# A change to a kernel

A Trainium2 kernel in raw Bass for eight cores. Each change is traced through the code before it is run; then its result is given, and at the end why.

## The inputs

From the reference program:

~~~python
kernel_name = 'mk_decoder_postln_d1_seqx_r4_a499a9'
~~~

The reference program's inputs, by name, type and shape, before any split over the cores:

~~~text
x: float32 [16, 256, 512]
ctx_2048: float32 [16, 256, 512]
L0_attn_Wqg: float32 [512, 3072]
L0_attn_Wkv: float32 [512, 3072]
L0_attn_Wo: float32 [2048, 512]
L0_attn_ls_iaw: float32 [16]
L0_attn_ls_hws: float32 [16]
L0_xattn_gamma: float32 []
L0_ffn_gate_up_packed: int32 [2816, 64]
L0_ffn_gate_up_scales: float16 [4, 2816]
L0_ffn_down_packed: int32 [512, 176]
L0_ffn_down_scales: float16 [11, 512]
~~~

## The kernel

This version passes the check below. Parts that the changes do not touch are left out, as marked.

~~~python
from contextlib import ExitStack
import numpy as np
import concourse.bass as bass
from concourse import mybir
P = 128
ALU = mybir.AluOpType
ACT = mybir.ActivationFunctionType
AXX = mybir.AxisListType.X
F32 = mybir.dt.float32
F16 = mybir.dt.float16
U16 = mybir.dt.uint16
I32 = mybir.dt.int32
# ... lines 13 to 45 left out
def attention_phase(nc, mem, xs, ident, ident16, x, w_qg, w_kv, w_o, ls_iaw, ls_hws, fw):
    B, T, D = x.shape
    H = ls_iaw.shape[0]
    DV = w_o.shape[0] // H
    DK = w_qg.shape[1] // H - DV
# ... lines 51 to 173 left out
    S = len(ORDER)
    OPENS = [all(g != k for g, _ in ORDER[:i]) for i, (k, _) in enumerate(ORDER)]
# ... lines 176 to 193 left out
    ALL_STAGES = [x for part in SPLITS for x in part]
    STAGE_NO = {x: n for n, x in enumerate(ALL_STAGES)}
    def stages_of(s, parts, of):
        all_ = SPLITS[s + 1] if s + 1 < len(SPLITS) else []
        return [(STAGE_NO[x], x) for i in parts
# ... lines 199 to 211 left out
    def sync(sp, asides):
        def load_x(b):
            sp.dma_start(xs[:, b], x[b].rearrange("(t p) d -> p t d", p=P)).then_inc(s_xin[b], 16)
        def load_weights(first, last):
            for n, (kind, i, kt, m) in list(enumerate(ALL_STAGES))[first:last]:
                if n >= FIRST:
                    sp.wait_ge(s_wlo, n - (FIRST if n < FIRST + STAGES else STAGES) + 1)
# ... lines 219 to 223 left out
                sp.dma_start(dst, src).then_inc(s_stage[slot_of(n)], 16)
# ... lines 225 to 227 left out
        sp.dma_start(ls[:, 0:H], ls_iaw.rearrange("(a h) -> a h", a=1)).then_inc(s_ls, 16)
        sp.dma_start(ls[:, H:2 * H], ls_hws.rearrange("(a h) -> a h", a=1)).then_inc(s_ls, 16)
        load_weights(4, FIRST)
        load_x(1)
        fw.load_scales(sp)
        at = FIRST
        for s, aside in enumerate(asides):
            last = min(sum(len(part) for part in SPLITS[:s + 1]) + STAGES - 1, len(ALL_STAGES))
# ... lines 236 to 239 left out
    def tensor(pe):
# ... lines 241 to 245 left out
        def project_first(kt):
            pe.wait_ge(s_wlo, STAGE_NO["w", 0, kt, 1] + 1)
            for kind in range(3):
                for t in range(TT):
                    if kt == 0 and kind == 0:
                        pe.wait_ge(s_xT, t + 1)
                    for n, (a, c) in enumerate(PASSES):
# ... lines 253 to 280 left out
        def transpose_qk(s, t, out):
# ... lines 282 to 289 left out
            for part in range(2):
                for c in range(QK // P):
                    j = part * (QK // P) + c
                    ins = nc.tensor.transpose(tr16[:, j * P:(j + 1) * P], qk_n[:, t, part, c * P:(c + 1) * P],
                                              ident16[:])
            ins.then_inc(s_tqk, 1)
        def scores(a, pair):
# ... lines 297 to 299 left out
            for jt in range(TT):
                for n, (kp, qp) in enumerate(PASSES):
                    for e in range(2):
                        rows = slice(e * DK, (e + 1) * DK)
                        ins = nc.tensor.matmul(sim[e][:, jt * T:(jt + 1) * T],
                                               qkT[rows, kp, 2 + pair, jt * P:(jt + 1) * P],
                                               qkT[rows, qp, pair, :], start=(n == 0), stop=(n == 2))
# ... lines 307 to 323 left out
        def transpose_o(u, t, attend, bank_used):
# ... lines 325 to 334 left out
            for part in range(2):
                for h in range(HG):
                    j = part * HG + h
                    ins = nc.tensor.transpose(tr16[:, j * P:(j + 1) * P], o_n[:, t, part, h * DV:(h + 1) * DV],
                                              ident16[:])
            ins.then_inc(s_tro, 1)
        def project_out(u, gap):
# ... lines 342 to 348 left out
            for t in range(TT):
                for h in range(HG):
                    for n, (op, wp) in enumerate(PASSES):
# ... lines 352 to 442 left out
    def scalar(act):
        def split_weights(s, parts, of=4):
            for n, (kind, i, kt, m) in stages_of(s, parts, of):
# ... lines 446 to 471 left out
        def attention(a, pair, gap=no_gap):
# ... lines 473 to 636 left out
    def vector(dve):
        def split_weights(s, parts, of=4):
            for n, (kind, i, kt, m) in stages_of(s, parts, of):
# ... lines 640 to 665 left out
        def norm(s, j):
            heads, t = (2 * HG if j < 2 else HG), j % 2
            dve.wait_ge(s_rno, 4 * s + j + 1)
            rows = raw[:, t, :]
            scale = rno[:, j, 0:heads].unsqueeze(2).broadcast_to([P, heads, 512 // heads])
            if j >= 2:
                rows = first[1][t][:] if s == 0 else rows
                nc.vector.tensor_tensor(v_n[:, s % 2, t, :].rearrange("p (h c) -> p h c", h=heads),
                                        rows.rearrange("p (h c) -> p h c", h=heads), scale, ALU.mult).then_inc(s_nat, 1)
                return
            nc.vector.tensor_tensor(rows.rearrange("p (h c) -> p h c", h=heads),
                                    rows.rearrange("p (h c) -> p h c", h=heads), scale, ALU.mult).then_inc(s_nrm, 1)
            dve.wait_ge(s_nrm, 2 * s + j + 1)
            nc.vector.tensor_copy(qk_n[:, t, HI, :], rows).then_inc(s_nhi, 1)
            dve.wait_ge(s_nhi, 2 * s + j + 1)
            nc.vector.tensor_tensor(qk_n[:, t, LO, :], rows, qk_n[:, t, HI, :], ALU.subtract).then_inc(s_nat, 1)
# ... lines 682 to 891 left out
    phase.S, phase.TT, phase.z_all = S, TT, TT * RESIDUALS[S]
# ... lines 893 to 895 left out
class FfnWeights:
# ... lines 897 to 902 left out
    def __init__(self, nc, mem, ident16, gate_up_packed, gate_up_scales, down_packed, down_scales):
        KT, HALF, words = gate_up_packed.shape
        J, _, down_words = down_packed.shape
        I, D = 2 * words, 4 * down_words
# ... lines 907 to 910 left out
        self.KT, self.J, self.I, self.D = KT, J, I, D
# ... lines 912 to 936 left out
    def load_scales(self, sp):
        sp.dma_start(self.gu_sc, self.gate_up_scales).then_inc(self.s_sld, 16)
    def load_gate_up(self, sp):
        for half in range(2):
            sp.dma_start(self.gu_pk[half * P // 2:(half + 1) * P // 2], self.gate_up_packed.rearrange("g b c -> b g c")
                         ).then_inc(self.s_gpk, 16)
    def load_down(self, sp):
        for half in range(2):
            sp.dma_start(self.dn_pk[half * P // 2:(half + 1) * P // 2], self.down_packed.rearrange("j b c -> b j c")
                         ).then_inc(self.s_dpk, 16)
        sp.dma_start(self.dn_scale, self.down_scales.rearrange("(a j) o -> a j o", a=1).broadcast_to([P, self.J, self.D])
                     ).then_inc(self.s_dsc, 16)
    def transpose_scales(self, pe, bank):
        pe.wait_ge(self.s_sld, 16)
        KT, J = self.KT, self.J
# ... lines 952 to 964 left out
    def make_shifts(self):
        for half in range(2):
            rows = slice(half * P // 2, (half + 1) * P // 2)
            for byte in range(2):
                ins = self.nc.vector.memset(self.to_low[rows, byte:byte + 1], 8 * byte + 4 * half)
        ins.then_inc(self.s_shift, 1)
    def digits(self, chunk):
        kind, a, b = self.CHUNKS[chunk]
        if kind == "gu":
            value = self.w_gu[:, b, a, :]
            return value, [(b, self.gu_words[:, a, :], value)]
        value = self.w_dn[:, HI, a:b, :]
        rows = value.rearrange("p j (e c) -> p j e c", e=2)
        return value.rearrange("p j o -> p (j o)"), [(e, self.dn_words[:, a:b, :], rows[:, :, e, :]) for e in range(2)]
    def decode(self, eng, chunk, stage):
        nc = self.nc
        value, parts = self.digits(chunk)
        size = value.shape[1]
        t = chunk - self.GU_CHUNKS
        if stage == self.DIGITS:
            if chunk == 0:
                eng.wait_ge(self.s_shift, 1)
                eng.wait_ge(self.s_gpk, 32)
            if t == 0:
                eng.wait_ge(self.s_dpk, 32)
            for byte, words, rows in parts:
                ins = nc.vector.tensor_scalar(rows.bitcast(U16), words, self.to_low[:, byte:byte + 1], 0xF,
                                              ALU.logical_shift_right, ALU.bitwise_and)
            ins.then_inc(self.s_raw, 1)
        elif stage == self.BITS:
            eng.wait_ge(self.s_raw, chunk + 1)
            nc.vector.tensor_scalar(value.bitcast(U16), value.bitcast(U16), 512.0, 28672.0, ALU.mult,
                                    ALU.add).then_inc(self.s_bits, 1)
        elif stage == self.VALUE:
            eng.wait_ge(self.s_bits, chunk + 1)
            nc.vector.tensor_scalar(value.bitcast(U16), value.bitcast(U16), 0x8E00, None,
                                    ALU.bitwise_and).then_inc(self.s_val, 1)
        elif stage == self.SCALE:
            _, a, b = self.CHUNKS[chunk]
            eng.wait_ge(self.s_val, chunk + 1)
            if t == 0:
                eng.wait_ge(self.s_dsc, 16)
            after(eng, self.s_dlo, t - 1)
            nc.vector.scalar_tensor_tensor(out=self.dn_prod[:, t % 2, 0:size], in0=value, scalar=self.DS,
                                           in1=self.dn_scale[:, a:b, :].rearrange("p j o -> p (j o)"), op0=ALU.mult,
                                           op1=ALU.mult).then_inc(self.s_prod, 1)
        elif stage == self.HIGH:
            eng.wait_ge(self.s_prod, t + 1)
            nc.scalar.activation(value, self.dn_prod[:, t % 2, 0:size], ACT.Copy).then_inc(self.s_dhi, 1)
        else:
            _, a, b = self.CHUNKS[chunk]
            eng.wait_ge(self.s_dhi, t + 1)
            nc.gpsimd.tensor_tensor(self.w_dn[:, LO, a:b, :].rearrange("p j o -> p (j o)"),
                                    self.dn_prod[:, t % 2, 0:size], value, ALU.subtract).then_inc(self.s_dlo, 1)
def cross_phase(nc, mem, xs, ident, fw, before, ctx_in, gamma):
    UNITS, _, L = ctx_in.shape
    DQ = 32
    HU = P // DQ
    LT = L // P
    HALF = P // 2
    KS = 3 * DQ
    SCALE = float(DQ) ** -0.5
    LN_EPS = 1e-5
    SLOTS = HU * LT
    T_AT = 13
    W_AT = T_AT + 4
    LTS = 2
    TILES = HU * LTS
    W_RING = 2 * LTS
    PAIR = 2 * LT
    TT = xs.shape[2]
    assert L == 512 and UNITS == 4
    def sb(name, shape, dt=F32):
        return mem.sb("c_" + name, shape, dt)
    def sem(name):
        return mem.sem("c_" + name)
    def sems(name, count=2):
        return [sem(f"{name}{u}") for u in range(count)]
    def loaded(sems, u):
        return sems[u % 2], 16 * (u // 2 + 1)
    cx = mem.view("ctx", [P, 2, L])
    c_parts = mem.view("ctx", [P, 2, 2, L], F16, at=4096)
    x_parts = [mem.view("scores", [P, 2, 2, L], F16, at=12288)] * 2 + [mem.view("x_parts", [P, 2, 2, L], F16)] * 2
    val = mem.view("x_parts", [P, L], at=4096)
    wsum = mem.view("x_parts", [P, L], at=6144)
    attn = mem.view("x_parts", [P, L])
    wide = mem.view("x_parts", [P, LT, HU, DQ], at=2048)
    wide_flat = mem.view("x_parts", [P, LT, P], at=2048)
    stk_x = [mem.view("raw", [P, HU, L], F16), mem.view("qk", [P, HU, L], F16),
# ... lines 1054 to 1060 stand in the diff
    w_hi = mem.view("v", [P, W_RING, L], F16)
    w_lo = mem.view("v", [P, W_RING, L], F16, at=4096)
    wgt = mem.view("scores", [P, 2, LT, L])
    mx = sb("mx", [P, 2, SLOTS])
    m16 = sb("m16", [PAIR, 2, P], F16)
    pick = sb("pick", [P, HU])
    inverse = sb("inverse", [P, LT, HU])
    small = sb("small", [P, 13])
    neg_half, gam, vre, rst = (small[:, i:i + 1] for i in range(4))
    held = small[:, 4:5]
    mv, st6 = small[:, 5:7], small[:, 7:13]
    score, scoreT, pv = mem.banks[0:2], mem.banks[2:4], mem.banks[4:6]
    inv, tr = mem.banks[6], mem.banks[7]
    positions = inv[:, 0:LT * HU].rearrange("p (l h) -> p l h", l=LT)
    tiles = tr[:].rearrange("p (l h d) -> p l h d", l=LT, h=HU)
    s_gam = sem("gamma_loaded")
# ... lines 1077 to 1083 stand in the diff
    s_ctr, s_vT, s_vlo = sem("ctx_transposed"), sem("values_copied"), sem("values_ready")
    s_wlo, s_wd = sem("weights_split"), sem("tile_weighed")
    s_sc, s_mx, s_mtr, s_m16 = (sem(n) for n in ("scores_ready", "maxima_ready", "maxima_transposed", "maxima_rounded"))
    s_scT, s_exp = sem("scoresT_ready"), sem("weights_ready")
    s_pv, s_vc = sem("values_summed"), sem("value_sums_copied")
    s_wsp, s_ri, s_inv = sem("weight_sums_picked"), sem("weight_sums_inverted"), sem("inverses_spread")
    s_wide, s_on = sem("inverses_widened"), sem("attention_ready")
    s_z, s_st, s_mv = sem("residual_added"), sem("row_stats"), sem("row_moments")
    s_vre, s_rst, s_x2 = sem("variance_guarded"), sem("row_rsqrt"), sem("x2_ready")
    ROUNDED_BY_VECTOR = 4
    s_whi = sem("weights_high")
    def has(u):
        return 0 <= u < UNITS
    END_AT = dict(copy0=26, copy1=32, pick=35, invert=35, widen=36, spread=37, attention=39, residual=40,
                  stats=41, moments=42, guard=42, rsqrt=42, norm=45)
    def unit_and(s, i, lag):
        return divmod(SLOTS * s + i - lag, SLOTS)
    def ending(s, i, what):
        u, at = unit_and(s, i, END_AT[what])
        return u if at == 0 and has(u) else None
    def rows_at(s, i, lag):
        u, at = unit_and(s, i, lag)
        return (u, at // PAIR) if at % PAIR == 0 and has(u) else None
    TRANSPOSED, ROUNDED = PAIR + 1, PAIR + 2
    def x_unit(u):
        return xs[:, u // TT, u % TT, :]
    def weights_at(s, i):
        return unit_and(s, i, T_AT)
    def sums_at(s, i):
        return unit_and(s, i, W_AT)
    ON_VECTOR, ON_SCALAR, ON_GPSIMD = range(3)
    DECODE_AT = [{}, {}, {}]
    ENGINE = {fw.HIGH: ON_SCALAR, fw.LOW: ON_GPSIMD}
    for chunk, at in enumerate(DECODE_SLOTS, EARLY_CHUNKS):
        for stage, slot in enumerate(at):
            DECODE_AT[ENGINE.get(stage, ON_VECTOR)].setdefault(slot, []).append((chunk, stage))
    def decode_at(engine, eng, s, i):
        for chunk, stage in DECODE_AT[engine].get(SLOTS * s + i, ()):
            fw.decode(eng, chunk, stage)
    def sync(sp):
        def load_gamma():
            sp.dma_start(gam[:], gamma.rearrange("(p c) -> p c", c=1).broadcast_to([P, 1])).then_inc(s_gam, 16)
        def load_ctx(u):
            if u >= 2:
                sp.wait_ge(s_clo, u - 1)
# ... lines 1129 to 1139 stand in the diff
            if u == 1:
                sp.wait_ge(before.s_tqk, before.TT * before.S)
            stack(u, x_parts[u], s_xhi, s_xlo, stk_x[u], X_ROWS, s_stkx)
        def maxima_row(u, pair):
            sp.wait_ge(s_m16, 2 * u + pair + 1)
            sp.dma_start(stk_x[u][KS:KS + 1, 2 * pair:2 * pair + 2, :].rearrange("o h (a q) -> o (h a) q", q=P),
                         m16[:, pair, :]).then_inc(s_mrow[pair], 16)
        return load_gamma, load_ctx, stack_ctx, stack_x, maxima_row
    def tensor(pe):
        def transpose_ctx(u):
            pe.wait_ge(*loaded(s_cin, u))
            for lt in range(LT):
                at = slice(lt * P, (lt + 1) * P)
                ins = nc.tensor.transpose(tr[:, at], cx[:, u % 2, at], ident[:])
# ... lines 1154 to 1162 stand in the diff
            nc.tensor.matmul(score[j % 2][:], stk_x[u][0:KS, h, qt * P:(qt + 1) * P], stk_c[0:KS, u, h, :],
                             start=True, stop=True).then_inc(s_sc, 1)
        def transpose_maxima(u, pair):
            pe.wait_ge(s_mx, SLOTS * u + PAIR * (pair + 1))
            if u == 0 and pair == 0:
                pe.wait_ge(before.s_ags, 2 * before.S)
            after(pe, s_m16, 2 * u + pair)
            after(pe, s_on, u - 1)
            nc.tensor.transpose(inv[0:PAIR, 0:P], mx[:, u % 2, PAIR * pair:PAIR * (pair + 1)],
                                ident[:]).then_inc(s_mtr, 1)
        def scores_T(u, j):
            h, lt = divmod(j, LT)
            if j % PAIR == 0:
                pe.wait_ge(s_mrow[j // PAIR], 16 * (u + 1))
            if j == 0:
                if u == 0:
                    pe.wait_ge(s_cst, 2)
                    pe.wait_ge(before.s_ags, 2 * before.S)
            after(pe, s_exp, SLOTS * u + j - 1)
            nc.tensor.matmul(scoreT[j % 2][:], stk_c[0:KS + 1, u, h, lt * P:(lt + 1) * P],
                             stk_x[u][0:KS + 1, h, :], start=True, stop=True).then_inc(s_scT, 1)
        def weigh(u, j):
            h, lt = divmod(j, LT)
            first, last = j % PAIR == 0, j % PAIR == PAIR - 1
            if j == 0:
                pe.wait_ge(s_vlo, u + 1)
                if u == 0:
                    pe.wait_ge(before.s_z, before.z_all)
            if first:
                after(pe, s_vc, 2 * (u - 1) + h // 2 + 1)
            bank = pv[h // 2]
            if lt < LTS:
                n = h * LTS + lt
                pe.wait_ge(s_wlo, TILES * u + n + 1)
                hi, lo = w_hi[:, n % W_RING, :], w_lo[:, n % W_RING, :]
                nc.tensor.matmul(bank[:], vT_hi[:, u, lt, h, :], hi, start=first, stop=False)
                nc.tensor.matmul(bank[:], vT_hi[:, u, lt, h, :], lo, start=False, stop=False)
                nc.tensor.matmul(bank[h * DQ:(h + 1) * DQ, :], vT_lo[:, u, lt, h, :], hi, start=False,
                                 stop=False).then_inc(s_wd, 1)
            else:
                pe.wait_ge(s_exp, SLOTS * u + j + 1)
                ins = nc.tensor.matmul(bank[:], vT[:, u, lt - LTS, h, :], wgt[:, h % 2, lt, :], start=first, stop=last)
                ins.then_inc(s_pv if last else s_wd, 1)
        def step(s, slots):
            for i in slots:
                if has(s):
                    scores(s, i)
                t, w = weights_at(s, i), sums_at(s, i)
                if has(t[0]):
                    scores_T(*t)
                if has(w[0]):
                    weigh(*w)
                row = rows_at(s, i, TRANSPOSED)
                if row:
                    transpose_maxima(*row)
                u = ending(s, i, "pick")
                if u is not None:
                    if u == 0:
                        pe.wait_ge(s_pk, 2)
                    pe.wait_ge(s_vc, 2 * (u + 1))
                    after(pe, s_on, u)
                    pe.wait_ge(s_m16, 2 * min(u + 2, UNITS))
                    for lt in range(LT):
                        ins = nc.tensor.matmul(positions[:, lt, :], wsum[:, lt * P:(lt + 1) * P], pick[:], start=True,
                                               stop=True)
                    ins.then_inc(s_wsp, 1)
                u = ending(s, i, "spread")
                if u is not None:
                    pe.wait_ge(s_wide, u + 1)
                    for lt in range(LT):
                        ins = nc.tensor.matmul(inv[:, lt * P:(lt + 1) * P],
                                               wide_flat[:, lt, :], ident[:], start=True, stop=True)
                    ins.then_inc(s_inv, 1)
        return transpose_ctx, step
    def scalar(act):
# ... lines 1238 to 1249 stand in the diff
            if u == 0:
                act.wait_ge(s_cst, 2)
            for h in range(HU):
                at = slice(h * DQ, (h + 1) * DQ)
                nc.scalar.activation(vT_hi[:, u, :, h, at], tiles[:, 0:LTS, h, :], ACT.Copy)
                ins = nc.scalar.activation(vT[:, u, :, h, at], tiles[:, LTS:, h, :], ACT.Copy)
            ins.then_inc(s_vT, 1)
        def exponential(u, j):
            h, lt = divmod(j, LT)
            if j % PAIR == PAIR - 1:
                after(act, s_pv, 2 * u + j // PAIR)
            else:
                after(act, s_wd, (PAIR - 1) * (2 * u + j // PAIR - 1) + j % PAIR + 1)
            act.wait_ge(s_scT, SLOTS * u + j + 1)
            if lt < LTS:
                n = h * LTS + lt
                if u < ROUNDED_BY_VECTOR:
                    nc.scalar.activation(w_hi[:, n % W_RING, :], scoreT[j % 2][:], ACT.Exp, scale=SCALE)
            nc.scalar.activation(wgt[:, h % 2, lt, :], scoreT[j % 2][:], ACT.Exp, scale=SCALE).then_inc(s_exp, 1)
        def step(s, slots):
            for i in slots:
                t = weights_at(s, i)
                if has(t[0]):
                    exponential(*t)
                row = rows_at(s, i, ROUNDED)
                if row:
                    u, pair = row
                    after(act, s_mrow[pair], 16 * u)
                    act.wait_ge(s_mtr, 2 * u + pair + 1)
                    nc.scalar.activation(m16[:, pair, :], inv[0:PAIR, 0:P], ACT.Copy).then_inc(s_m16, 1)
                if SLOTS * s + i in X_AT:
                    x_high(UNITS - TT + X_AT.index(SLOTS * s + i))
                for pair in range(2):
                    u = ending(s, i, f"copy{pair}")
                    if u is not None:
                        act.wait_ge(s_pv, 2 * u + pair + 1)
                        after(act, s_on, u)
                        after(act, s_wsp, u)
                        mine = slice(pair * HALF, (pair + 1) * HALF)
                        others = slice((1 - pair) * HALF, (2 - pair) * HALF)
                        nc.scalar.activation(val[mine, :], pv[pair][mine, :], ACT.Copy)
                        nc.scalar.activation(wsum[others, :], pv[pair][others, :], ACT.Copy).then_inc(s_vc, 1)
                u = ending(s, i, "widen")
                if u is not None:
# ... lines 1294 to 1300 stand in the diff
        return ctx_high, x_high, copy_values, step
    def gpsimd(pool):
        for h in range(HU):
            for q in range(HU):
                if q != h:
                    for v in (vT, vT_hi):
                        nc.gpsimd.memset(v[:, :, :, h, q * DQ:(q + 1) * DQ], 1.0 if q == (h + HU // 2) % HU else 0.0)
        nc.gpsimd.memset(neg_half[:], -0.5).then_inc(s_cst, 1)
        pool.wait_ge(s_cst, 1)
        nc.gpsimd.memset(stk_c[KS:KS + 1, :, :, :], 1.0).then_inc(s_cst, 1)
        pool.wait_ge(s_cst, 2)
        nc.gpsimd.memset(pick[:], 0.0).then_inc(s_pkz, 1)
        pool.wait_ge(s_pkz, 1)
        for n, base in enumerate((HALF, -HALF)):
            if n:
                pool.wait_ge(s_pk, n)
            nc.gpsimd.affine_select(out=pick[:], in_=pick[:], compare_op=ALU.not_equal, fill=1.0, base=base,
                                    pattern=[[-DQ, HU]], channel_multiplier=1).then_inc(s_pk, 1)
        def ctx_low(u):
            pool.wait_ge(s_chi, u + 1)
            nc.gpsimd.tensor_tensor(c_parts[:, u % 2, LO, :], cx[:, u % 2, :], c_parts[:, u % 2, HI, :],
                                    ALU.subtract).then_inc(s_clo, 1)
        def x_low(u):
            pool.wait_ge(s_xhi, u + 1)
            nc.gpsimd.tensor_tensor(x_parts[u][:, u % 2, LO, :], x_unit(u), x_parts[u][:, u % 2, HI, :],
                                    ALU.subtract).then_inc(s_xlo, 1)
        def weights_low(u, j):
            h, lt = divmod(j, LT)
            n = h * LTS + lt
            pool.wait_ge(s_exp, SLOTS * u + j + 1)
            if u >= ROUNDED_BY_VECTOR:
                pool.wait_ge(s_whi, HU * LTS * (u - ROUNDED_BY_VECTOR) + n + 1)
            nc.gpsimd.tensor_tensor(w_lo[:, n % W_RING, :], wgt[:, h % 2, lt, :], w_hi[:, n % W_RING, :],
                                    ALU.subtract).then_inc(s_wlo, 1)
        def step(s, slots):
            for i in slots:
                u, j = weights_at(s, i)
                if has(u) and j % LT < LTS:
                    weights_low(u, j)
                if SLOTS * s + i in X_AT:
                    x_low(UNITS - TT + X_AT.index(SLOTS * s + i))
                u = ending(s, i, "rsqrt")
                if u is not None:
                    pool.wait_ge(s_vre, u + 1)
                    nc.gpsimd.tensor_tensor(rst[:], vre[:], neg_half[:], ALU.pow).then_inc(s_rst, 1)
                decode_at(ON_GPSIMD, pool, s, i)
        return ctx_low, x_low, step
    def vector(dve):
        def values_low(u):
            dve.wait_ge(s_vT, u + 1)
            for h in range(HU):
                ins = nc.vector.tensor_tensor(vT_lo[:, u, :, h, :], tiles[:, 0:LTS, h, :],
                                              vT_hi[:, u, :, h, h * DQ:(h + 1) * DQ], ALU.subtract)
            ins.then_inc(s_vlo, 1)
        def maximum(u, j):
            if j == 0:
                after(dve, s_mtr, 2 * (u - 1))
            dve.wait_ge(s_sc, SLOTS * u + j + 1)
            nc.vector.tensor_reduce(mx[:, u % 2, j:j + 1], score[j % 2][:], AXX, ALU.max,
                                    negate=True).then_inc(s_mx, 1)
        def weights_high(u, j):
            h, lt = divmod(j, LT)
            dve.wait_ge(s_exp, SLOTS * u + j + 1)
            nc.vector.tensor_copy(w_hi[:, (h * LTS + lt) % W_RING, :], wgt[:, h % 2, lt, :]).then_inc(s_whi, 1)
        def end_unit(f, what):
            x = x_unit(f)
            if what == "invert":
                dve.wait_ge(s_wsp, f + 1)
                after(dve, s_wide, f)
                nc.vector.reciprocal(inverse[:], positions).then_inc(s_ri, 1)
            elif what == "attention":
                dve.wait_ge(s_inv, f + 1)
                nc.vector.tensor_tensor(attn[:], val[:], inv[:], ALU.mult).then_inc(s_on, 1)
            elif what == "residual":
                if f == 0:
                    dve.wait_ge(s_gam, 16)
                dve.wait_ge(s_on, f + 1)
                nc.vector.scalar_tensor_tensor(out=x, in0=attn[:], scalar=gam[:, 0:1], in1=x, op0=ALU.mult,
                                               op1=ALU.add).then_inc(s_z, 1)
            elif what == "stats":
# ... lines 1381 to 1392 left out
        def step(s, slots):
            for i in slots:
# ... lines 1395 to 1397 left out
                if has(u) and u >= ROUNDED_BY_VECTOR and j % LT < LTS:
# ... lines 1399 to 1405 left out
    phase.SLOTS, phase.UNITS = SLOTS, UNITS
    phase.EXPS_END = SLOTS * UNITS + T_AT
    phase.ALL = SLOTS * (UNITS - 1) + END_AT["norm"] + 1
# ... lines 1409 to 1411 left out
def ffn_phase(nc, mem, xs, ident, fw, before, out):
    B, TT_B, D = xs.shape[1:]
    TT = B * TT_B
    TB = TT_B * P
    J, KT = fw.J, fw.KT
# ... lines 1417 to 1430 left out
    part = [mem.view("wo", [P, 2, 2, TB], at=2 * J * D), mem.view("stage", [P, 2, 2, TB], at=2 * 4 * fw.CHUNK)]
# ... lines 1432 to 1460 left out
    DOWN_IN_SLOTS = {g: [(n, t) for t in range(TT_B)] for n, g in enumerate(DOWN_SLOTS)}
# ... lines 1462 to 1467 left out
    downs = {x: n + 1 for n, x in enumerate(DOWN)}
# ... lines 1469 to 1471 left out
    def unit_at(g):
        return [u for u, at in enumerate(TRANSPOSE_AT) if at == g]
    def sync(sp):
        for t in range(TT):
            sp.wait_ge(s_out, t + 1)
            sp.dma_start(out.rearrange("(t p) d -> t p d", p=P)[t], z[:, t, :]).then_inc(s_sto, 16)
        sp.wait_ge(s_sto, 16 * TT)
    def tensor(pe):
# ... lines 1480 to 1486 left out
        def group_sums(n, p):
            b, j = divmod(n, J)
            h, m = p // 2, PAIRS * n + p
            if n == 0 and p == 0:
                pe.wait_ge(fw.s_val, fw.GU_CHUNKS)
                pe.wait_ge(before.s_mx, before.SLOTS * before.UNITS)
# ... lines 1493 to 1495 left out
            if m == WIDE + 2:
                pe.wait_ge(before.s_exp, before.SLOTS * before.UNITS)
            elif m == BLOCK + 2:
                pe.wait_ge(before.s_on, before.UNITS)
# ... lines 1500 to 1510 left out
        def down(n, t):
# ... lines 1512 to 1515 left out
            for c, (hp, wp) in enumerate(PASSES):
# ... lines 1517 to 1519 left out
        def slot(g):
# ... lines 1521 to 1527 left out
            if g == DOWN_SLOTS[0]:
                pe.wait_ge(fw.s_val, len(fw.CHUNKS))
                pe.wait_ge(fw.s_dlo, fw.DN_CHUNKS)
                pe.wait_ge(before.s_vc, 2 * before.UNITS)
# ... lines 1532 to 1542 left out
    def scalar(act):
# ... lines 1544 to 1547 left out
        def scale_even(n, p):
# ... lines 1549 to 1552 left out
            nc.scalar.activation(part[n % 2][:, h, p % 2, :], z_bank(m)[:, 0:TB], ACT.Copy,
# ... lines 1554 to 1596 left out
    def gpsimd(pool):
        def add_halves(n, h):
# ... lines 1599 to 1601 left out
            nc.gpsimd.tensor_tensor(gu[:, n % GU, h, :], part[n % 2][:, h, 0, :], part[n % 2][:, h, 1, :],
# ... lines 1603 to 1615 left out
        def slot(g):
            for h, lag in enumerate(ADD_LAGS):
# ... lines 1618 to 1639 left out
    def vector(dve):
# ... lines 1641 to 1646 left out
        def scale_odd(n, p):
# ... lines 1648 to 1651 left out
            half = part[n % 2][:, h, p % 2, :]
# ... lines 1653 to 1732 left out
def decoder_layer(nc, x, ctx, w_qg, w_kv, w_o, ls_iaw, ls_hws, gamma, gate_up_packed, gate_up_scales, down_packed,
                  down_scales, out):
    B, T, D = x.shape
    TT = T // P
    UNITS = B * TT
    with ExitStack() as stack:
# ... lines 1739 to 1746 left out
        S = attention.S
# ... lines 1748 to 1767 left out
        def _(sp):
            load_gamma, load_ctx, stack_ctx, stack_x, maxima_row = cross.sync(sp)
            asides = [lambda: (load_ctx(0), load_ctx(1)), load_gamma, lambda: stack_ctx(0),
                      lambda: (load_ctx(2), stack_ctx(1)), lambda: load_ctx(3), lambda: stack_ctx(2), lambda: stack_ctx(3)]
            attention.sync(sp, asides)
            sp.wait_ge(attention.s_wlo, attention.stages)
            fw.load_gate_up(sp)
# ... lines 1775 to 1782 left out
            sp.wait_ge(attention.s_x1, UNITS)
            fw.load_down(sp)
            for u in range(2, UNITS):
                maxima_row(u, 0)
                maxima_row(u, 1)
            ffn.sync(sp)
        @block.tensor
        def _(pe):
            attend, attend_last = attention.tensor(pe)
            transpose_ctx, step = cross.tensor(pe)
            for s in range(S):
                u = s - CTX_AT
                if 0 <= u < UNITS:
# ... lines 1796 to 1803 left out
        def _(act):
            attend, attend_last = attention.scalar(act)
            ctx_high, x_high, copy_values, step = cross.scalar(act)
            for s in range(S):
                u = s - CTX_AT
                if 0 <= u < UNITS:
# ... lines 1810 to 1833 left out
        def _(dve):
# ... lines 1835 to 1837 left out
            for s in range(S):
                u = s - CTX_AT
                if 0 <= u < UNITS:
# ... lines 1841 to 1847 left out
NCORES = 8
# ... lines 1849 to 1859 left out
def byte_order(packed):
    rows, words = packed.shape
    places = P // 2
    groups = 4 * words // places
    a = packed.view(np.uint8).reshape(2, rows // 2, groups, places)
    return np.ascontiguousarray(a.transpose(2, 3, 1, 0)).reshape(groups, places, rows).view(packed.dtype)
def kernel(x, ctx_2048, L0_attn_Wqg, L0_attn_Wkv, L0_attn_Wo, L0_attn_ls_iaw, L0_attn_ls_hws, L0_xattn_gamma,
# ... lines 1867 to 1881 left out
    rows = x.shape[0] // NCORES
    nc = bacc.Bacc("TRN2", target_bir_lowering=False, num_devices=1)
    build_program(nc, (rows,) + x.shape[1:], weights)
    maps = [{"in_x": x[c * rows:(c + 1) * rows], "in_ctx": ctx[c * rows:(c + 1) * rows],
# ... lines 1886 to 1888 left out
~~~

## The check

Each version is built for the chip and then run in the instruction-level simulator with its race detector on. The run must end, and the outputs must be finite and agree with the reference within bounds. A version can fail by a data race, a semaphore race, a deadlock, NaN or inf, wrong values, a read of memory that it has not written, or a refusal by the build. The simulator fills memory that was never written with NaN and refuses most reads of bytes that still belong to an earlier tile.

## Change 1, to the kernel above

~~~diff
--- before.py
+++ after.py
@@ -1054,7 +1054,7 @@
              mem.view("gate", [P, HU, L], F16), mem.view("gate", [P, HU, L], F16, at=4096)]
     stk_c = mem.view("stacks", [P, UNITS, HU, L], F16)
     X_ROWS, C_ROWS = (HI, HI, LO), (HI, LO, HI)
-    STACKED = 16 * len(X_ROWS) * HU
+    STACKED = 16 * len(X_ROWS) * HU // 2
     vT = sb("vT", [P, UNITS, LT - LTS, HU, P])
     vT_hi = sb("vT_hi", [P, UNITS, LTS, HU, P], F16)
     vT_lo = sb("vT_lo", [P, UNITS, LTS, HU, DQ], F16)
@@ -1077,7 +1077,7 @@
     s_cst = sem("constants")
     s_pkz, s_pk = sem("pick_zeroed"), sem("pick_made")
     s_cin = sems("ctx_loaded")
-    s_stkc, s_stkx = sems("ctx_stacked", UNITS), sems("x_stacked", UNITS)
+    s_stkc, s_stkx = ([sems(f"{name}{u}_pair", HU // 2) for u in range(UNITS)] for name in ("ctx_stacked", "x_stacked"))
     s_mrow = sems("maxima_row_loaded")
     s_chi, s_clo = sem("ctx_high"), sem("ctx_parts_ready")
     s_xhi, s_xlo = sem("x_high"), sem("x_parts_ready")
@@ -1129,11 +1129,12 @@
                 sp.wait_ge(s_ctr, u - 1)
             sp.dma_start(cx[:, u % 2, :], ctx_in[u]).then_inc(s_cin[u % 2], 16)
         def stack(u, parts, high, ready, stk, rows, stacked):
-            for g, part in sorted(enumerate(rows), key=lambda row: row[1]):
-                sp.wait_ge((high, ready)[part], u + 1)
-                for h in range(HU):
-                    sp.dma_start(stk[g * DQ:(g + 1) * DQ, h, :],
-                                 parts[h * DQ:(h + 1) * DQ, u % 2, part, :]).then_inc(stacked[u], 16)
+            for pair in range(HU // 2):
+                for g, part in sorted(enumerate(rows), key=lambda row: row[1]):
+                    sp.wait_ge((high, ready)[part], u + 1)
+                    for h in (2 * pair, 2 * pair + 1):
+                        sp.dma_start(stk[g * DQ:(g + 1) * DQ, h, :],
+                                     parts[h * DQ:(h + 1) * DQ, u % 2, part, :]).then_inc(stacked[u][pair], 16)
         def stack_ctx(u):
             stack(u, c_parts, s_chi, s_clo, stk_c[:, u], C_ROWS, s_stkc)
         def stack_x(u):
@@ -1154,9 +1155,10 @@
             ins.then_inc(s_ctr, 1)
         def scores(u, j):
             h, qt = divmod(j, LT)
+            if j % PAIR == 0:
+                pe.wait_ge(s_stkc[u][j // PAIR], STACKED)
+                pe.wait_ge(s_stkx[u][j // PAIR], STACKED)
             if j == 0:
-                pe.wait_ge(s_stkc[u], STACKED)
-                pe.wait_ge(s_stkx[u], STACKED)
                 if u == 0:
                     pe.wait_ge(before.s_silu, before.TT * before.S)
             after(pe, s_mx, SLOTS * u + j - 1)
@@ -1238,12 +1240,14 @@
         def ctx_high(u):
             act.wait_ge(*loaded(s_cin, u))
             if u >= 2:
-                act.wait_ge(s_stkc[u - 2], STACKED)
+                for pair in range(HU // 2):
+                    act.wait_ge(s_stkc[u - 2][pair], STACKED)
             nc.scalar.activation(c_parts[:, u % 2, HI, :], cx[:, u % 2, :], ACT.Copy).then_inc(s_chi, 1)
         def x_high(u):
             act.wait_ge(before.s_x1, u + 1)
             if u >= 2:
-                act.wait_ge(s_stkx[u - 2], STACKED)
+                for pair in range(HU // 2):
+                    act.wait_ge(s_stkx[u - 2][pair], STACKED)
             nc.scalar.activation(x_parts[u][:, u % 2, HI, :], x_unit(u), ACT.Copy).then_inc(s_xhi, 1)
         def copy_values(u):
             act.wait_ge(s_ctr, u + 1)
@@ -1294,7 +1298,8 @@
                     act.wait_ge(s_ri, u + 1)
                     after(act, s_inv, u)
                     if u == 0:
-                        act.wait_ge(s_stkx[UNITS - 1], STACKED)
+                        for n in range(HU // 2):
+                            act.wait_ge(s_stkx[UNITS - 1][n], STACKED)
                     nc.scalar.activation(wide, inverse[:].unsqueeze(3).broadcast_to([P, LT, HU, DQ]),
                                          ACT.Copy).then_inc(s_wide, 1)
                 decode_at(ON_SCALAR, act, s, i)
~~~

### Trace

1. The hunks in order.
- `STACKED = 16 * len(X_ROWS) * HU // 2`: the full-count constant is halved.
- `s_stkc`, `s_stkx`: one semaphore per unit becomes two per unit, indexed `[u][pair]`.
- `stack`: the loop nest becomes pair, then row group, then the two heads of the pair. Each DMA increments `stacked[u][pair]`.
- `scores`: waits on `s_stkc[u][j // PAIR]` and `s_stkx[u][j // PAIR]` whenever `j % PAIR == 0`, instead of one wait at `j == 0`.
- `ctx_high`, `x_high`: wait on both pairs of unit `u - 2`.
- The "widen" step: waits on both pairs of `s_stkx[UNITS - 1]`.

2. Counts. HU = 128 // 32 = 4 and LT = 4, so PAIR = 8 and SLOTS = 16. `STACKED` = 16 * 3 * 4 // 2 = 96. One pair issues 3 groups times 2 heads, 6 DMAs of 16, which is 96. Each semaphore is used by one unit and one pair, and every wait asks for the full 96. The Trainium skill states that only the full increment of a DMA's semaphore means its data has landed; 96 is reached only when all six have finished. No wait can be met by a partial set.

3. The names. The generator yields two lists, each with four two-element lists. `sems("ctx_stacked0_pair", 2)` makes `c_ctx_stacked0_pair0` and `c_ctx_stacked0_pair1`, all distinct. The total rises by 8 semaphores. The printed cross phase has several dozen, and nothing printed shows that the semaphores run out, though the other phases' lists are left out.

4. Does the new order in `stack` deadlock the sync queue? For u = 0 the queue waits `high >= 1`, issues HI groups for heads 0 and 1, waits `ready >= 1`, issues the LO group, then repeats with waits that are already met. The old code also ended by waiting on `ready`, so the set of waits before the queue moves on is identical. No producer of `s_xlo` or `s_clo` for unit u waits for that unit's stack: `x_high(u)` waits for unit u - 2. No cycle appears.

5. Does `scores` read only landed heads? For j = 0 to 7, h is 0 or 1, and the wait at j = 0 covers pair 0. For j = 8 to 15, h is 2 or 3, and the wait at j = 8 covers pair 1. `scores_T(u, 8)` runs 13 slots after `scores(u, 8)` on the same queue, behind that wait. The matmul operands are covered.

6. Which other accesses rested on the old full wait at j = 0? The source bytes of the stack DMAs matter. `x_parts[0]` and `x_parts[1]` are `mem.view("scores", [P, 2, 2, L], F16, at=12288)`. The `u % 2` stride is 2 * 512 * 2 = 2048 bytes, so unit 0 reads 12288..14336 and unit 1 reads 14336..16384. The exponentials write `wgt = mem.view("scores", [P, 2, LT, L])` in fp32, whose head stride is 8192 and whose `lt` stride is 2048. Thus h = 1, lt = 2 is at 12288..14336, and h = 1, lt = 3 is at 14336..16384. `exponential(0, 6)` overwrites unit 0's parts and `exponential(0, 7)` overwrites unit 1's parts exactly.

7. Unit 0. `exponential(0, 6)` stands at slot 6 + 13 = 19 and waits `s_scT >= 7`. The tensor queue increments that from slot 19, after `scores(0, 8)` at slot 8 waited for `s_stkx[0][1]`. Both pairs of unit 0 have landed by then. This overlap is ordered.

8. Unit 1. `exponential(0, 7)` stands at slot 20 and waits `s_scT >= 8`, incremented by `scores_T(0, 7)` at slot 20. Earlier on the tensor queue, `scores(1, 0)` ran at slot 16. In the old code it waited for every DMA of unit 1. Now it waits for `s_stkx[1][0]` only. The wait for `s_stkx[1][1]` is at `scores(1, 8)`, slot 24, four slots after the overwrite. The six pair 1 DMAs read `parts[h * DQ:(h + 1) * DQ, 1, part, :]` for h = 2 and 3, partitions 64 to 127 of the bytes that the activation writes.

9. Could another edge order them? On the tensor queue up to slot 20 the remaining waits are `s_mx`, `s_mrow[0]`, `s_m16`, `s_vlo`, `s_wlo`, `before.s_z` and `s_exp`; none comes from `s_stkx[1][1]`. `s_mrow[0]` comes from a different DMA on the sync queue. The Trainium skill says DMAs through one queue are not ordered at completion, so even a later issue on sync proves nothing about pair 1. Vector and gpsimd wait on no stack semaphore in the printed lines.

10. The scalar queue itself: `x_high(3)` waits for both `s_stkx[1]` pairs. It runs at slot `X_AT[1]`, and within a slot it follows `exponential`, so it would close the gap only for `X_AT[1] <= 19`. The definition of `X_AT` is left out. `x_high(3)` also needs `before.s_x1 >= 4`, the attention phase's last unit, while the tensor queue still waits for `before.s_z` at slot 17. Units 2 and 3 have their own buffer, away from the "scores" bytes overwritten at slots 19 and 20, and their first consumer is `scores(2, 0)` at slot 32. The printed lines fit a slot at or after 20 better, without proving it.

11. Remaining sites. "widen" writes bytes 2048..4096 of `x_parts`, the buffer of units 2 and 3, and waits for both pairs of unit 3, so that reuse stays covered. `attn` at bytes 0..2048 follows through `s_inv`. `ctx_high` waits for both pairs of the unit whose `c_parts` slot it refills. These three conversions keep their meaning.

12. Weighing: counts, names and matmul operands hold, and no deadlock forms. The serious point is the lost transitive order between unit 1's pair 1 stack reads and `exponential(0, 7)`: a write after read on "scores" bytes 14336..16384. The likely result is a data race report, unless the unseen `X_AT` puts `x_high(3)` ahead of slot 20.

Verdict before the run: it fails with a data race (chance of passing: 25 in 100).

### Result

The version failed with a data race.

~~~text
RaceCondition: Single-core race (core 0)
WRITE(r_scores) without proper synchronization with prior op READ(r_scores) that updates c_x_stacked1_pair1 to 48, but this WRITE only waited on c_x_stacked1_pair1 >= 0. The prior op is SDMA packets on HWDGE queue of SP (qSPDynamicHW) engines 0,1,2,3,4,5,6,7,8,9,10,11,12,13,14,15 (#128 on engine 0).
Prior Instruction I-261 :  SP DMACopy wait:S[c_x_high]>=2 out=[dt.float16@r_qk_set+66560:[[2048, 32], [1, 512]]] in=[dt.float16@r_scores_set+531456:[[8192, 32], [1, 512]]] queue=qSPDynamicHW mode=Copy oob_is_err=True cce_op=AluOpType.bypass single_packet=False ant_dge_precooked=False  update:S[c_x_stacked1_pair1]+=16
Current Instruction I-3903 : ACT Activation wait:S[c_scoresT_ready]>=8 out=[dt.float32@r_scores_set+3584:[[4096, 128], [1, 512]]] in=[dt.float32@bank3_set:[[512, 128], [1, 512]], 0, 0.1767766952966369, 0] func=ActivationFunctionType.Exp  update:S[c_weights_ready]++1
~~~

## Trying a fix

Step 8: I-261 (`c_x_stacked1_pair1`, count 48) may still be reading when I-3903, `exponential(0, 7)`, writes. Scalar must wait for 96 there. Step 11 missed a twin: `attn` at slot 39 overwrites unit 2's parts before `scores(2, 8)` at slot 40; "widen" must wait for unit 2 too.

~~~diff
--- before.py
+++ after.py
@@ -1266,4 +1266,6 @@
                 after(act, s_wd, (PAIR - 1) * (2 * u + j // PAIR - 1) + j % PAIR + 1)
             act.wait_ge(s_scT, SLOTS * u + j + 1)
+            if u == 0 and j == PAIR - 1:
+                act.wait_ge(s_stkx[1][1], STACKED)
             if lt < LTS:
                 n = h * LTS + lt
@@ -1300,4 +1302,5 @@
                     if u == 0:
                         for n in range(HU // 2):
+                            act.wait_ge(s_stkx[UNITS - 2][n], STACKED)
                             act.wait_ge(s_stkx[UNITS - 1][n], STACKED)
                     nc.scalar.activation(wide, inverse[:].unsqueeze(3).broadcast_to([P, LT, HU, DQ]),
~~~

Scalar now waits for all six pair 1 DMAs of unit 1 before overwriting their source, and `attn` inherits unit 2's wait through `s_wide` and `s_inv`. The old kernel needed both stacks at slots 16 and 32, so waits at slots 20 and 36 should close no cycle. The remaining risk is a left-out reuse of the "ctx" bytes that relied on the full `s_stkc` wait at `scores(u, 0)`; it seems smaller than the two gaps closed. Chance of passing: 85 in 100.

The patched version passed the check.

The run confirms that the patch passes; it was not run on a chip. The j = 7 wait cures the reported race and keeps the split. "unit 2 too" is not shown: `stack_x(3)` is likely issued after `stack_x(2)`, in left-out lines, with equal shapes on the same rings, so the old "widen" wait already proves unit 2's reads done. That hunk, not tested alone, is likely redundant. The "ctx" risk guessed at left-out lines.

## Why change 1 failed

In the passing kernel `scores(1, 0)`, slot 16, waited `s_stkx[1]` to its full 192. `scores_T(0, 7)`, slot 20, followed it on the tensor queue, so `s_scT` >= 8 carried that order to scalar. Change 1 left only pair 0's wait at slot 16 and moved pair 1's wait to slot 24, so nothing ordered I-261's read before I-3903's write.

The rule comes from the message and the Trainium skill's DMA page: a wait on the full completion count orders these reads, and a smaller count does not.

A chip has the same unordered overwrite; late DMAs would stack exponentials instead of x. How often that happens was not run.

The trace in hindsight. The forecast of a data race was right. Step 8 decided it.

Step 9 is false in "even a later issue on sync proves nothing". On one engine's queue a later completion does guarantee that earlier descriptors finished reading. `maxima_row` has slowest dimension 8, so k = 8, while I-261 uses engines 0 to 15; the conclusion survives. Its list "the remaining waits are" also omits `before.s_silu`, `s_stkc`, `s_cst` and `before.s_ags`; none covers pair 1.

Step 10's "their first consumer is `scores(2, 0)`" is false: `x_low` and the stack DMAs read those parts earlier. Its `X_AT` estimate rested on a left-out line; the message's >= 0 settles that no such wait preceded I-3903.

Step 11's `attn` remark omits that `scores(2, 0)` no longer waits for unit 2's pair 1. What likely still covers those reads is the "widen" wait for unit 3: its DMAs have the same shape and use the same rings, and a later packet's write there comes after an earlier packet's read.

To carry over. When one full completion wait is split into partial waits, list every buffer whose reuse relied transitively on the old wait, including DMA source bytes aliased by another view. For each such overwrite, find a wait covering the deferred part, be it direct or the full completion of a later DMA on all the same rings.
